# A change to a kernel

A Trainium2 kernel in raw Bass. Each change is traced through the code before it is run; then its result is given, and at the end why.

## The inputs

From the reference program:

~~~python
kernel_name = 'mk_hybrid_d1_jaxref_r4_ea9ce1'
~~~

The reference program's inputs, by name, type and shape:

~~~text
L0_attn_a_x: float32 [4, 1024, 512]
L0_attn_a_in_proj_w: float32 [2192, 512]
L0_attn_a_conv_w: float32 [1152, 4]
L0_attn_a_conv_b: float32 [1152]
L0_attn_a_dt_bias: float32 [16]
L0_attn_a_A_log: float32 [16]
L0_attn_a_D: float32 [16]
L0_attn_a_norm_w: float32 [1024]
L0_attn_a_out_proj_w: float32 [512, 1024]
L0_attn_b_in_proj_w: float32 [512, 2368]
L0_attn_b_conv_w: float32 [1280, 4]
L0_attn_b_conv_b: float32 [1280]
L0_attn_b_A_log: float32 [64]
L0_attn_b_D: float32 [64]
L0_attn_b_dt_bias: float32 [64]
L0_attn_b_norm_w: float32 [1024]
L0_attn_b_out_proj_w: float32 [1024, 512]
L0_ffn_in_gamma: float32 [512]
L0_ffn_in_beta: float32 [512]
L0_ffn_agg_w: float32 [512, 512]
L0_ffn_agg_b: float32 [512]
L0_ffn_pn_gamma: float32 [512]
L0_ffn_pn_beta: float32 [512]
L0_ffn_d1_w: float32 [512, 2048]
L0_ffn_d1_b: float32 [2048]
L0_ffn_d2_w: float32 [2048, 512]
L0_ffn_d2_b: float32 [512]
L0_ffn_bc_w: float32 [512, 512]
L0_ffn_bc_b: float32 [512]
L0_ffn_gate_w: float32 [512, 512]
L0_ffn_gate_b: float32 [512]
L0_ffn_out_gamma: float32 [512]
L0_ffn_out_beta: float32 [512]
~~~

## The kernel

This version passes the check below. Parts that the changes do not touch are left out, as marked.

~~~python
from contextlib import ExitStack
import concourse.bass as bass
from concourse import mybir
F32 = mybir.dt.float32
F32R = mybir.dt.float32r
BF16 = mybir.dt.bfloat16
ALU = mybir.AluOpType
ACT = mybir.ActivationFunctionType
P = 128
DM = 512
KD = DM // P
E = 1024
KE = E // P
BATCH, SEQ = 4, 1024
TOK = BATCH * SEQ
SUP = 256
NSUP = TOK // SUP
SUP_PER_BATCH = SEQ // SUP
TAPS = 4
# ... lines 20 to 26 stand in the diff
def clear_signals(nc, signals):
    for s in signals:
        nc.sync.sem_clear(s)
    nc.all_engine_barrier()
class Steps:
    def __init__(self):
        self.base, self.n = 0, 0
# ... lines 34 to 36 left out
    def section(self, base):
        done = self.base + self.n
        self.base, self.n = base, 0
        return done
class Mixer:
    def __init__(self, tag, heads, head_dim, state, eps, gate_scale, conv_scale, gate_first):
        self.tag, self.H, self.HP, self.N = tag, heads, head_dim, state
# ... lines 44 to 50 stand in the diff
def newton_rsqrt(dve, nc, link, r, v, tmp):
    link(nc.vector.tensor_tensor(tmp, r, r, ALU.mult))
    link(nc.vector.tensor_tensor(tmp, tmp, v, ALU.mult))
    link(nc.vector.tensor_scalar(tmp, tmp, -0.5, 1.5, ALU.mult, ALU.add))
    link(nc.vector.tensor_tensor(r, r, tmp, ALU.mult))
def build_constants(nc, ctx):
    def sb(name, shape, dt=F32):
        return ctx.enter_context(nc.sbuf_tensor(name, shape, dt))
    c = {}
    c["ident"] = sb("ident", [P, P])
    c["tri_le"] = sb("tri_le", [P, P])
# ... lines 62 to 76 stand in the diff
        def _(pool):
            k = [0]
            def step(ins):
                ins.then_inc(made, 1)
# ... lines 81 to 126 stand in the diff
    ctx = ExitStack()
    with ctx:
        def sb(name, shape, dt=F32):
            return ctx.enter_context(nc.sbuf_tensor(f"{cfg.tag}_{name}", shape, dt))
        signals = []
        def sig(name):
            signals.append(ctx.enter_context(nc.semaphore(f"{cfg.tag}_{name}")))
            return signals[-1]
# ... lines 135 to 151 left out
        cv = sb("cv", [P, NB, SUP])
        xs = sb("xs", [P, KE, SUP])
        bcs = sb("bcs", [P, 2, SUP])
        z_raw = sb("z_raw", [P, 2, E])
        zs = sb("zs", [P, 2, E])
# ... lines 157 to 170 stand in the diff
        xw = sb("xw", [P, E])
        state = sb("state", [P, E])
# ... lines 173 to 178 left out
        work, seg, ybank = psum["work"], psum["seg"], psum["y"]
# ... lines 180 to 191 left out
        work_full = sig("work_full")
# ... lines 193 to 200 left out
        silu_done = sig("silu_done")
        zs_done = sig("zs_done")
        xt_ready = sig("xt_ready")
        bt_ready = sig("bt_ready")
        aa_ready = sig("aa_ready")
# ... lines 206 to 212 stand in the diff
        kept = sig("kept")
        y1_ready = sig("y1_ready")
        y1x_ready = sig("y1x_ready")
        xw_ready = sig("xw_ready")
        dec_done = sig("dec_done")
        state_ready = sig("state_ready")
        seg_full = sig("seg_full")
        exp_done = sig("exp_done")
        m_ready = sig("m_ready")
        ydiag_done = sig("ydiag_done")
        yy_done = sig("yy_done")
        yz_done = sig("yz_done")
# ... lines 225 to 229 left out
        pro_uses = (["xnT0", "xnT1", "dt"] + [f"blk{b}" for b in range(NB)] + [f"z{k}" for k in range(4)]
                    + [f"xT{k}" for k in range(4)] + ["BT"])
        tile_end = ["yT{j}a", "yT{j}b", "out{j}"]
        fill0 = ["xnT0", "xnT1", "dt"] + [f"blk{b}" for b in range(NB)]
# ... lines 234 to 240 stand in the diff
            steps += ["small1", "state0a", f"ydiag0.{NS - 1}", "state0b", "yT0a", "yT0b", "out0",
                      "yoff1a", "yoff1b"]
            for s in range(NS):
                steps += [f"seg1.{s}"] + ([f"ydiag1.{s - 1}"] if s else [])
            steps += ["state1a", "state1b", f"ydiag1.{NS - 1}"]
# ... lines 246 to 257 left out
        class Section:
# ... lines 259 to 261 left out
            def full(self, name):
                return self.base + self.uses.index(name) + 1
            def bank(self, name):
                return work[self.uses.index(name) % 2]
# ... lines 266 to 275 left out
        def freed(eng, name, i, n):
            if name[:3] == "xnT":
                eng.wait_ge(xnT_ready, FREE + n * 2 + int(name[3]) + 1)
            elif name == "dt":
                eng.wait_ge(raw_ready, FREE + n + 1)
            elif name[:3] == "blk":
                eng.wait_ge(tap_ready, FREE + n * NB + int(name[3:]) + 1)
            elif name[0] == "z":
                eng.wait_ge(z_ready, FREE + n * 4 + int(name[1]) + 1)
            elif name[:2] == "xT":
# ... lines 286 to 291 stand in the diff
                eng.wait_ge(y1_ready, FREE + i * 4 + 2 * int(name[4]) + "ab".index(name[5]) + 1)
            elif name[:5] == "state":
                eng.wait_ge(state_ready, FREE + i * 4 + 2 * int(name[5]) + "ab".index(name[6]) + 1)
            elif name[:2] == "yT":
                eng.wait_ge(yzT_ready, FREE + i * 4 + 2 * int(name[2]) + "ab".index(name[3]) + 1)
            elif name[:3] == "out":
                eng.wait_ge(out_done, FREE + i * 2 + int(name[3]) + 1)
            else:
                raise ValueError(name)
        with nc.Block() as block:
# ... lines 302 to 322 left out
                def step(i, m):
                    if m is not None:
                        load_x(m)
                    sp.wait_ge(stored, STORED + 16 * i)
                    sp.dma_start(x_res[:], xs_src[i]).then_inc(res_loaded, 16)
                    sp.wait_ge(out_done, FREE + 2 * i + 2)
                    sp.dma_start(xs_dst[i], x_res[:]).then_inc(stored, 16)
# ... lines 330 to 336 left out
            def _(pe):
# ... lines 338 to 342 left out
                def use(name, sec):
# ... lines 344 to 350 left out
                    if name[:3] == "xnT":
                        j = int(name[3])
                        pe.wait_ge(xn_ready, FREE + 2 * n + j + 1)
                        for k in range(KD):
                            mm = nc.tensor.transpose(bank[:, k * P:(k + 1) * P], xn[:, j, k * P:(k + 1) * P], ident[:])
                    elif name == "dt":
                        pe.wait_ge(xnT_ready, FREE + 2 * n + 2)
                        for j in range(2):
                            for k in range(KD):
                                mm = nc.tensor.matmul(bank[:, j * H:(j + 1) * H], xnT[:, k, j * P:(j + 1) * P],
                                                      w_in[:, k, cfg.dt_col:cfg.dt_col + H],
                                                      start=(k == 0), stop=(k == KD - 1))
                    elif name[:3] == "blk":
                        col, m = cfg.blocks[int(name[3:])]
                        mm = project(bank[0:m, 0:SUP], col, m, sec)
                    elif name[0] == "z":
                        j, half = divmod(int(name[1]), 2)
                        for k in range(KD):
                            mm = nc.tensor.matmul(bank[:, :], xnT[:, k, j * P:(j + 1) * P],
                                                  w_in[:, k, half * 512:(half + 1) * 512],
                                                  start=(k == 0), stop=(k == KD - 1))
                    elif name[:2] == "xT":
                        j, half = divmod(int(name[2]), 2)
                        pe.wait_ge(silu_done, FREE + 2 * n + 1)
                        for q in range(4):
                            mm = nc.tensor.transpose(bank[:, q * P:(q + 1) * P],
                                                     xs[:, half * 4 + q, j * P:(j + 1) * P], ident[:])
                    elif name == "BT":
                        pe.wait_ge(silu_done, FREE + 2 * n + 2)
# ... lines 380 to 395 stand in the diff
                        mm = nc.tensor.matmul(bank[:, :], bcs[0:N, 1, j * P:(j + 1) * P],
                                              state[0:N, q * 512:(q + 1) * 512], start=True, stop=True)
                    elif name[:5] == "state":
                        j, q = int(name[5]), "ab".index(name[6])
                        pe.wait_ge(xw_ready, FREE + 2 * i + j + 1)
                        mm = nc.tensor.matmul(bank[0:N, :], bt[:, j, :], xw[:, q * 512:(q + 1) * 512],
                                              start=True, stop=True)
                    elif name[:2] == "yT":
                        j, q = int(name[2]), "ab".index(name[3])
                        pe.wait_ge(yz_done, FREE + 2 * i + j + 1)
                        for b in range(4):
                            mm = nc.tensor.transpose(bank[:, b * P:(b + 1) * P],
                                                     yz[:, (q * 4 + b) * P:(q * 4 + b + 1) * P], ident[:])
                    else:
                        j = int(name[3])
                        pe.wait_ge(yzT_ready, FREE + 2 * (2 * i + j) + 2)
                        for k in range(KE):
                            mm = nc.tensor.matmul(bank[:, :], yzT[:, k, :], w_out[:, k, :],
# ... lines 414 to 431 stand in the diff
                    if s == 0:
                        pe.wait_ge(yy_done, FREE + tile)
                    for h in range(8):
                        head = 8 * s + h
                        mm = nc.tensor.matmul(ybank[:, head * HP:(head + 1) * HP], decay[:, s % 2, h, :],
                                              xdt[:, j, head * HP:(head + 1) * HP], start=True, stop=True)
                    mm.then_inc(ydiag_done, 1)
# ... lines 439 to 460 left out
            def _(act):
                steps = Steps()
                def link(ins):
                    ins.then_inc(a_chain, 1)
                    act.wait_ge(a_chain, steps.next())
# ... lines 466 to 504 left out
                def xt_copy(sec, k):
                    j, half = divmod(k, 2)
                    act.wait_ge(work_full, sec.full(f"xT{k}"))
                    if k == 0:
                        act.wait_ge(y1x_ready, FREE + 2 * sec.n)
                        act.wait_ge(xdt_done, FREE + 2 * sec.n)
                    nc.scalar.copy(xt[:, j, half * 512:(half + 1) * 512], sec.bank(f"xT{k}")[:, :]
                                   ).then_inc(xt_ready, 1)
                def bt_copy(sec):
                    act.wait_ge(work_full, sec.full("BT"))
# ... lines 515 to 525 stand in the diff
                    act.wait_ge(seg_full, u + 1)
                    act.wait_ge(ydiag_done, FREE + u - 1)
                    nc.scalar.activation(decay[:, s % 2].rearrange("p h l -> p (h l)"), seg[s % 2][:, :], ACT.Exp
                                         ).then_inc(exp_done, 1)
                def square(sec, j):
                    tile = 2 * sec.i + j
                    src = yz if cfg.gate_first else yy
                    if cfg.gate_first:
                        act.wait_ge(yz_done, FREE + tile + 1)
# ... lines 535 to 537 left out
                    act.wait_ge(y1x_ready, FREE + tile + 1)
                    nc.scalar.activation(skip[:], src[:], ACT.Square, accum_out=ss[:]).then_inc(sq_done, 1)
                def out_rsqrt(sec, j):
# ... lines 541 to 544 left out
                    nc.scalar.activation(rr[:], rr[:], ACT.Exp, scale=-0.5).then_inc(r1_ready, 1)
                def yzT_copy(sec, j, q):
                    tile = 2 * sec.i + j
                    name = f"yT{j}" + "ab"[q]
                    act.wait_ge(work_full, sec.full(name))
                    act.wait_ge(out_done, FREE + tile)
                    nc.scalar.copy(yzT[:, q * 4:(q + 1) * 4, :],
# ... lines 552 to 558 stand in the diff
                            block_copy(sec, b)
                def tile_finish(sec, j):
# ... lines 561 to 564 left out
                def supertile(sec, with_next):
                    if with_next:
# ... lines 567 to 569 left out
                        fill = spread(list(range(NB)), NS)
                    else:
                        fill = [[]] * NS
# ... lines 573 to 619 left out
            def _(dve):
                steps = Steps()
                def link(ins):
                    ins.then_inc(v_chain, 1)
                    dve.wait_ge(v_chain, steps.next())
# ... lines 625 to 656 left out
                def conv_blocks(sec, pair):
                    dve.wait_ge(tap_ready, FREE + sec.n * NB + pair[-1] + 1)
                    for t in range(HALO):
                        for b in pair:
                            m = cfg.blocks[b][1]
                            ins = nc.vector.scalar_tensor_tensor(
# ... lines 663 to 671 left out
                def halo(sec):
# ... lines 673 to 677 left out
                    nc.vector.tensor_scalar(pre[0:N, KE:NB, 0:HALO], pre[0:N, KE:NB, SUP:SUP + HALO], kn, None,
                                            ALU.mult).then_inc(halo_done, 1)
                def keep_column(sec):
                    n = sec.n
                    dve.wait_ge(kept, FREE + n)
                    k = c["keep"][:, n:n + 1] if isinstance(n, int) else c["keep"][:, bass.ds(n, 1)]
                    nc.vector.tensor_scalar(kcol[:], ones[:, 0:1], k, None, ALU.mult).then_inc(kcol_ready, 1)
# ... lines 685 to 692 stand in the diff
                    dve.wait_ge(ydiag_done, FREE + 2 * n * NS)
                    dve.wait_ge(xw_ready, FREE + 2 * n)
                    for j in range(2):
                        dve.wait_ge(xt_ready, FREE + 4 * n + 2 * j + 2)
                        nc.vector.tensor_tensor(xdt[:, j, :].rearrange("p (h q) -> p h q", h=H),
# ... lines 698 to 725 stand in the diff
                        name = f"yoff{j}" + "ab"[q]
                        dve.wait_ge(work_full, sec.full(name))
# ... lines 728 to 746 stand in the diff
                    for q in range(2):
                        name = f"state{j}" + "ab"[q]
                        dve.wait_ge(work_full, sec.full(name))
                        half = state[0:N, q * 512:(q + 1) * 512]
                        nc.vector.tensor_tensor(half, half, sec.bank(name)[0:N, :], ALU.add
                                                ).then_inc(state_ready, 1)
                def gate(sec, j):
                    tile = 2 * sec.i + j
                    dve.wait_ge(ydiag_done, FREE + NS * (tile + 1))
# ... lines 756 to 767 left out
                def out_add(sec, j):
# ... lines 769 to 773 left out
                    dve.wait_ge(work_full, sec.full(f"out{j}"))
                    nc.vector.scalar_tensor_tensor(out=x_res[:, j, :], in0=sec.bank(f"out{j}")[:, :], scalar=rr[:],
# ... lines 776 to 783 stand in the diff
                        fill = spread(list(range(NB)), NS)
                    else:
                        fill = [[]] * NS
                    from_state(sec, 0)
                    for s in range(NS):
                        slot_mult(sec, 0, s)
                        if fill[s]:
                            conv_blocks(sec, fill[s])
# ... lines 792 to 798 stand in the diff
                    for s in range(NS):
# ... lines 800 to 827 left out
                for k in range(KE):
                    ins = nc.vector.tensor_scalar(w_out[:, k, :], w_out[:, k, :], norm_w[:, k:k + 1], None, ALU.mult)
# ... lines 830 to 842 left out
                norm_stats(1)
# ... lines 844 to 850 stand in the diff
                    assert steps.n == per, (steps.n, per)
                steps.section((NSUP - 2) * per + base)
                supertile(last_but_one(), True)
# ... lines 854 to 880 stand in the diff
                    pool.wait_ge(xt_ready, FREE + 4 * i + 2 * j + 2)
                    pool.wait_ge(sq_done, FREE + tile)
                    nc.gpsimd.tensor_tensor(skip[:].rearrange("p (h q) -> p h q", h=H),
                                            xt[:, j, :].rearrange("p (h q) -> p h q", h=H),
                                            d_skip[:].unsqueeze(2).to_broadcast([P, H, HP]), ALU.mult
                                            ).then_inc(p_chain, 1)
                    pool.wait_ge(y1_ready, FREE + 2 * tile + 2)
                    pool.wait_ge(p_chain, tile + 1)
                    nc.gpsimd.tensor_tensor(y1[:], y1[:], skip[:], ALU.add).then_inc(y1x_ready, 1)
                    pool.wait_ge(xdt_done, FREE + tile + 1)
# ... lines 891 to 904 stand in the diff
                    tile_steps(i, 0, None)
                    tile_steps(i, 1, None)
        clear_signals(nc, signals)
def ffn_phase(nc, tag, c, psum, x_src, x_dst, w):
    K_STEPS, HID = 4, 2048
    KH = HID // P
# ... lines 911 to 918 left out
    with ctx:
        def sb(name, shape, dt=F32):
            return ctx.enter_context(nc.sbuf_tensor(f"{tag}_{name}", shape, dt))
        signals = []
        def sig(name):
            signals.append(ctx.enter_context(nc.semaphore(f"{tag}_{name}")))
            return signals[-1]
# ... lines 926 to 930 left out
        rows = {k: sb(f"{k}_row", [P, DM]) for k in ("gate_b", "bc_b", "out_gamma", "out_beta")}
# ... lines 932 to 947 left out
        seg, ybank, work = psum["seg"], psum["y"], psum["work"]
# ... lines 949 to 1009 left out
                def step(b, m):
                    if m is not None:
                        sp.wait_ge(x1_ready, FREE + NT * m)
                        sp.dma_start(x_in[:], src_t[m]).then_inc(x_loaded, 16)
                    sp.wait_ge(stored, STORED + 16 * b)
                    sp.dma_start(x_res[:], src_t[b]).then_inc(res_loaded, 16)
                    sp.wait_ge(done, FREE + NT * b + NT)
                    sp.dma_start(dst_t[b], x_res[:]).then_inc(stored, 16)
# ... lines 1018 to 1113 left out
                def link(ins):
                    ins.then_inc(a_chain, 1)
                    act.wait_ge(a_chain, steps.next())
# ... lines 1117 to 1150 left out
                def step(b, n, m, par):
                    if n is not None:
                        x1T_copy(n, 0)
                        x1T_copy(n, 1)
                    if m is not None:
                        act.wait_ge(var_ready, m + 1)
                        rsqrt(r_in[:], v_in[:], r0_ready)
                    if n is not None:
                        x1T_copy(n, 2)
                    act.wait_ge(var2_ready, b + 1)
                    rsqrt(r_out[:], v_out[:], r2_ready)
                    if n is not None:
                        x1T_copy(n, 3)
                        for t in range(NT):
                            sigmoid(n, 1 - par, t)
                        nc.scalar.preload_act_table_set(EXP_LN_TABLE)
# ... lines 1167 to 1178 left out
                def link(ins):
                    ins.then_inc(v_chain, 1)
                    dve.wait_ge(v_chain, steps.next())
# ... lines 1182 to 1276 left out
                def step(b, n, m, par):
                    if m is not None:
                        statistics(m)
                    if n is not None:
                        add_gate_bias(n, 1 - par, 0)
                    for t in range(NT):
                        dve.wait_ge(gated, FREE + NT * b + t + 1)
                        ins = nc.vector.tensor_tensor(x1[:, at(par, t), :], x1[:, at(par, t), :],
                                                      gate[:, at(par, t), :], ALU.add)
                        if t == NT - 1:
                            link(ins)
                    for t in range(NT):
                        ins = nc.vector.bn_stats(stats2[:, t, :], x1[:, at(par, t), :])
                    link(ins)
                    nc.vector.memset(carrier[:], 0.0)
                    for t in range(NT):
                        ins = nc.vector.bn_aggr(mv2[:, t, :], stats2[:, t, :])
                    link(ins)
                    nc.vector.tensor_scalar(v_out[:], mv2[:, :, 1], EPS, None, ALU.add
                                            ).then_inc(var2_ready, 1)
                    if n is not None:
                        add_gate_bias(n, 1 - par, 1)
                    dve.wait_ge(r2_ready, b + 1)
                    newton_rsqrt(dve, nc, link, r_out[:], v_out[:], t_in[:])
                    for t in range(NT):
                        nc.vector.tensor_scalar(gate[:, at(par, t), :], x1[:, at(par, t), :], mv2[:, t, 0:1],
                                                r_out[:, t:t + 1], ALU.subtract, ALU.mult).then_inc(normed, 1)
                    if n is not None:
                        add_gate_bias(n, 1 - par, 2)
                    if m is not None:
                        scale_in(m)
                        dve.wait_ge(normed, NT * b + NT)
                        for t in range(NT):
                            make_x1(m, par, t)
                    if n is not None:
                        add_gate_bias(n, 1 - par, 3)
                    for t in range(NT):
                        dve.wait_ge(scaled, NT * b + t + 1)
                        dve.wait_ge(res_beta, NT * b + t + 1)
                        nc.vector.tensor_tensor(x_res[:, t, :], x_res[:, t, :], gate[:, at(par, t), :], ALU.add
                                                ).then_inc(done, 1)
# ... lines 1318 to 1331 left out
                def step(b, par):
                    for t in range(NT):
                        pool.wait_ge(gate_ready, NT * b + t + 1)
                        nc.gpsimd.tensor_tensor(gate[:, at(par, t), :], gate[:, at(par, t), :], msg[:], ALU.mult
                                                ).then_inc(gated, 1)
                    pool.wait_ge(res_loaded, 16 * b + 16)
                    for t in range(NT):
                        nc.gpsimd.tensor_tensor(x_res[:, t, :], x_res[:, t, :], rows["out_beta"][:], ALU.add
                                                ).then_inc(res_beta, 1)
                    for t in range(NT):
                        pool.wait_ge(normed, NT * b + t + 1)
                        nc.gpsimd.tensor_tensor(gate[:, at(par, t), :], gate[:, at(par, t), :], rows["out_gamma"][:],
                                                ALU.mult).then_inc(scaled, 1)
# ... lines 1345 to 1352 left out
def build(nc, out, **a):
# ... lines 1354 to 1362 left out
    with ExitStack() as ctx:
        psum = {
            "work": [ctx.enter_context(nc.psum_tensor(f"work{k}", [P, 512], F32)) for k in range(2)],
            "seg": [ctx.enter_context(nc.psum_tensor(f"seg{k}", [P, 1024], F32)) for k in range(2)],
            "y": ctx.enter_context(nc.psum_tensor("y", [P, 1024], F32)),
# ... lines 1368 to 1398 left out
~~~

## The check

Each version is built for the chip and then run in the instruction-level simulator with its race detector on. The run must end, and the outputs must be finite and agree with the reference within bounds. A version can fail by a data race, a semaphore race, a deadlock, NaN or inf, wrong values, a read of memory that it has not written, or a refusal by the build. The simulator fills memory that was never written with NaN and refuses most reads of bytes that still belong to an earlier tile. The race detector takes semaphore waits and drains, with what follows from them, as order. Queue order serves between TensorE's matmuls and transposes, except in the row-tile case below; on another engine it does not order a compute instruction's write after an earlier compute instruction's read, whatever the distance. It also counts as data races, when nothing orders them, two engines on one PSUM bank and 32-partition quadrant, reads included; two matmuls from different row tiles of one tiling mode into one bank and quadrant; and two Pool instructions in which different Q7 cores both read or both write the same 16 partitions, the cores being counted from each operand's start partition. A wait on an engine's compute instruction covers its earlier compute instructions. Most reads of SBUF or PSUM bytes last written under another tensor's name are refused, padding included.

## Change 1, to the kernel above

~~~diff
--- before.py
+++ after.py
@@ -20,7 +20,7 @@
 HALO = TAPS - 1
 LN_EPS = 1e-5
 FLOOR = -104.0
-MASKED = -30000.0
+LARGE = 3.0e38
 FREE = 2
 EXP_LN_TABLE = "natural_log_exp_and_others"
 STORED = 16
@@ -44,7 +44,8 @@
         self.eps, self.gate_scale, self.conv_scale, self.gate_first = eps, gate_scale, conv_scale, gate_first
         self.groups = heads // 4
         self.slots = self.groups // 2
-        self.chunks = max(1, self.groups // 4)
+        self.sets = max(1, heads // 32)
+        self.rows = min(P, 4 * heads)
         self.blocks = [(E + b * P, P) for b in range(KE)] + [(2 * E, state), (2 * E + state, state)]
         self.dt_col = 2 * E + 2 * state
         self.proj = self.dt_col + heads
@@ -62,15 +63,15 @@
     c["tri_gt"] = sb("tri_gt", [P, P])
     c["ones"] = sb("ones", [P, P])
     c["mean_w"] = sb("mean_w", [P, P])
-    c["ident_bf"] = sb("ident_bf", [P, P], BF16)
-    c["masked_bf"] = sb("masked_bf", [P, 4, P], BF16)
-    c["in_group"] = sb("in_group", [P, 16])
-    c["in_head"] = sb("in_head", [P, 4])
+    c["of_head"] = sb("of_head", [P, 8])
+    c["low_row"], c["sign_row"] = sb("low_row", [P, 1]), sb("sign_row", [P, 1])
+    c["l_row"], c["s_row"] = sb("l_row", [P, 1]), sb("s_row", [P, 1])
     c["keep"] = sb("keep", [P, NSUP + 1])
-    c["lhs"] = [sb("lhs_hi", [P, 16, P], F32R), sb("lhs_lo", [P, 16, P], F32R)]
-    c["rhs"] = [sb("rhs_hi", [P, 4, P], F32R), sb("rhs_lo", [P, 4, P], F32R)]
-    grp = sb("grp", [P, 2, 16])
-    hd = sb("hd", [P, 4, 32])
+    c["lhs"] = sb("lhs", [P, 2, P], F32R)
+    c["rhs"] = [sb("rhs0", [P, 8, P], F32R), sb("rhs1", [P, 8, P], F32R)]
+    hd = sb("hd", [P, 8, 16])
+    low = sb("low", [P, 8, 8])
+    lrow = sb("lrow", [P, 16, 4])
     made, built = (ctx.enter_context(nc.semaphore(n)) for n in ("const_made", "const_built"))
     with nc.Block() as block:
         @block.gpsimd
@@ -81,46 +82,42 @@
                 k[0] += 1
                 pool.wait_ge(made, k[0])
             for t, v in (("ident", 0.0), ("tri_le", 1.0), ("tri_gt", 1.0), ("ones", 1.0), ("mean_w", 1.0 / DM),
-                         ("ident_bf", 0.0), ("masked_bf", 0.0), ("keep", 1.0)):
+                         ("keep", 1.0)):
                 step(nc.gpsimd.memset(c[t][:], v))
-            step(nc.gpsimd.memset(grp[:], 1.0))
-            step(nc.gpsimd.memset(hd[:], 0.0))
+            for t in (hd, low, lrow):
+                step(nc.gpsimd.memset(t[:], 0.0))
             step(nc.gpsimd.affine_select(out=c["ident"][:], in_=c["ident"][:], compare_op=ALU.not_equal, fill=1.0,
                                          base=0, pattern=[[-1, P]], channel_multiplier=1))
-            step(nc.gpsimd.affine_select(out=c["ident_bf"][:], in_=c["ident_bf"][:], compare_op=ALU.not_equal,
-                                         fill=1.0, base=0, pattern=[[-1, P]], channel_multiplier=1))
             step(nc.gpsimd.affine_select(out=c["tri_le"][:], in_=c["tri_le"][:], compare_op=ALU.is_ge, fill=0.0,
                                          base=0, pattern=[[1, P]], channel_multiplier=-1))
             step(nc.gpsimd.affine_select(out=c["tri_gt"][:], in_=c["tri_gt"][:], compare_op=ALU.is_gt, fill=0.0,
                                          base=0, pattern=[[-1, P]], channel_multiplier=1))
-            step(nc.gpsimd.affine_select(out=c["masked_bf"][:], in_=c["masked_bf"][:], compare_op=ALU.is_ge,
-                                         fill=MASKED, base=0, pattern=[[0, 4], [1, P]], channel_multiplier=-1))
-            step(nc.gpsimd.affine_select(out=grp[:], in_=grp[:], compare_op=ALU.is_ge, fill=0.0,
-                                         base=0, pattern=[[-64, 2], [-4, 16]], channel_multiplier=1))
-            step(nc.gpsimd.affine_select(out=grp[:], in_=grp[:], compare_op=ALU.is_ge, fill=0.0,
-                                         base=3, pattern=[[64, 2], [4, 16]], channel_multiplier=-1))
             step(nc.gpsimd.affine_select(out=hd[:], in_=hd[:], compare_op=ALU.not_equal, fill=1.0,
-                                         base=0, pattern=[[-1, 4], [-4, 32]], channel_multiplier=1))
+                                         base=0, pattern=[[-1, 8], [-8, 16]], channel_multiplier=1))
+            step(nc.gpsimd.affine_select(out=low[:], in_=low[:], compare_op=ALU.not_equal, fill=1.0,
+                                         base=-8, pattern=[[-1, 8], [-16, 8]], channel_multiplier=1))
+            step(nc.gpsimd.affine_select(out=lrow[:], in_=lrow[:], compare_op=ALU.not_equal, fill=1.0,
+                                         base=0, pattern=[[-1, 16], [-32, 4]], channel_multiplier=1))
             for b in range(BATCH):
                 step(nc.gpsimd.memset(c["keep"][:, b * SUP_PER_BATCH:b * SUP_PER_BATCH + 1], 0.0))
             c["steps"] = k[0]
         @block.vector
         def _(dve):
             dve.wait_ge(made, c["steps"])
-            nc.vector.tensor_tensor(c["in_group"][:], grp[:, 0], grp[:, 1], ALU.add).then_inc(built, 1)
-            nc.vector.tensor_reduce(c["in_head"][:], hd[:], mybir.AxisListType.X, ALU.add).then_inc(built, 1)
-            dve.wait_ge(built, 2)
-            for part in range(2):
-                nc.vector.tensor_copy(c["lhs"][part][0:64], c["in_group"][0:64].unsqueeze(2).to_broadcast([64, 16, P])
-                                      ).then_inc(built, 1)
-                nc.vector.tensor_copy(c["rhs"][part][64:P], c["in_head"][64:P].unsqueeze(2).to_broadcast([64, 4, P])
-                                      ).then_inc(built, 1)
-            dve.wait_ge(built, 6)
+            nc.vector.tensor_reduce(c["of_head"][:], hd[:], mybir.AxisListType.X, ALU.add).then_inc(built, 1)
+            nc.vector.tensor_reduce(c["low_row"][:], low[:].rearrange("p a b -> p (a b)"), mybir.AxisListType.X, ALU.add
+                                    ).then_inc(built, 1)
+            nc.vector.tensor_reduce(c["l_row"][:], lrow[:].rearrange("p a b -> p (a b)"), mybir.AxisListType.X, ALU.add
+                                    ).then_inc(built, 1)
+            dve.wait_ge(built, 3)
+            nc.vector.tensor_scalar(c["sign_row"][:], c["low_row"][:], -2.0, 1.0, ALU.mult, ALU.add).then_inc(built, 1)
+            nc.vector.tensor_scalar(c["s_row"][:], c["l_row"][:], -1.0, 1.0, ALU.mult, ALU.add).then_inc(built, 1)
+            dve.wait_ge(built, 5)
     return c
 def mixer_phase(nc, cfg, c, mem, psum, x_src, x_dst, w):
-    H, HP, N, NS, G = cfg.H, cfg.HP, cfg.N, cfg.slots, cfg.groups
+    H, HP, N, NS = cfg.H, cfg.HP, cfg.N, cfg.slots
     NB = len(cfg.blocks)
-    CHG = G // cfg.chunks
+    NSET, R = cfg.sets, cfg.rows
     ident, tri_le, tri_gt, ones = c["ident"], c["tri_le"], c["tri_gt"], c["ones"]
     xs_src = x_src.rearrange("(s j p) d -> s p j d", p=P, j=2)
     xs_dst = x_dst.rearrange("(s j p) d -> s p j d", p=P, j=2)
@@ -157,14 +154,15 @@
         raw, sp_e = sb("raw", [P, 2, H]), sb("sp_e", [P, 2, H])
         dt = sb("dt", [P, 2, H])
         a_step = sb("a_step", [P, 2, H])
-        aa = sb("aa", [P, 2, P])
+        aa = sb("aa", [P, 2, NS, 4, 8])
         xt = sb("xt", [P, 2, E])
         bt = sb("bt", [P, 2, N])
         xdt = sb("xdt", [P, 2, E])
-        cs3 = sb("cs3", [P, 3, H])
-        e3 = sb("e3", [P, 3, H])
-        gt = sb("gt", [P, P])
-        hi, lo = sb("hi", [P, P], F32R), sb("lo", [P, P], F32R)
+        cs3 = sb("cs3", [P, 3, 2, H])
+        e3 = sb("e3", [P, 3, 2, H])
+        gt = sb("gt", [P, 2, P])
+        hi = sb("hi", [P, NSET, P], F32R)
+        parts, l_side = sb("parts", [P, NSET, P]), sb("l_side", [P, NSET, P])
         decay = sb("decay", [P, 2, 8, P])
         y1 = sb("y1", [P, E])
         skip = sb("skip", [P, E])
@@ -206,7 +204,9 @@
         xdt_done = sig("xdt_done")
         cs3_ready = sig("cs3_ready")
         hilo_ready = sig("hilo_ready")
-        rhs_ready = sig("rhs_ready")
+        gt_ready = sig("gt_ready")
+        l_side_ready = sig("l_side_ready")
+        rhs_ready = [sig("rhs0_ready"), sig("rhs1_ready")]
         lhs_ready = sig("lhs_ready")
         e3_ready = sig("e3_ready")
         kcol_ready = sig("kcol_ready")
@@ -234,7 +234,7 @@
         def spread(names, slots):
             return [names[len(names) * s // slots:len(names) * (s + 1) // slots] for s in range(slots)]
         def schedule(with_next):
-            steps = ["small0"] + (["xnT0", "xnT1", "dt"] if with_next else []) + ["yoff0a", "yoff0b"]
+            steps = ["sums", "GT", "small0"] + (["xnT0", "xnT1", "dt"] if with_next else []) + ["yoff0a", "yoff0b"]
             fill = spread(fill0[3:], NS) if with_next else [[]] * NS
             for s in range(NS):
                 steps += [f"seg0.{s}"] + fill[s] + ([f"ydiag0.{s - 1}"] if s else [])
@@ -286,6 +286,10 @@
                 eng.wait_ge(xt_ready, FREE + n * 4 + int(name[2]) + 1)
             elif name == "BT":
                 eng.wait_ge(bt_ready, FREE + n + 1)
+            elif name == "sums":
+                eng.wait_ge(cs3_ready, i + 1)
+            elif name == "GT":
+                eng.wait_ge(gt_ready, i + 1)
             elif name[:5] == "small":
                 eng.wait_ge(hilo_ready, FREE + i * 2 + int(name[5]) + 1)
             elif name[:4] == "yoff":
@@ -380,16 +384,24 @@
                         for j in range(2):
                             mm = nc.tensor.matmul(bank[:, j * N:(j + 1) * N], bcs[0:N, 0, j * P:(j + 1) * P],
                                                   ident[0:N, 0:N], start=True, stop=True)
+                    elif name == "sums":
+                        pe.wait_ge(aa_ready, i + 1)
+                        for k, tri in enumerate((tri_le, tri_gt, ones)):
+                            mm = nc.tensor.matmul(bank[:, k * 2 * H:(k + 1) * 2 * H], tri[:],
+                                                  aa[:, :, :, 0, :].rearrange("p j g e -> p (j g) e"),
+                                                  start=True, stop=True)
+                    elif name == "GT":
+                        pe.wait_ge(silu_done, FREE + 2 * i + 2)
+                        for j in range(2):
+                            mm = nc.tensor.matmul(bank[:, j * P:(j + 1) * P], bcs[0:N, 0, j * P:(j + 1) * P],
+                                                  bcs[0:N, 1, j * P:(j + 1) * P], start=True, stop=True)
                     elif name[:5] == "small":
                         j = int(name[5])
                         pe.wait_ge(aa_ready, i + 1)
-                        pe.wait_ge(silu_done, FREE + 2 * i + 2)
-                        nc.tensor.matmul(bank[:, 0:H], tri_le[:], aa[:, j, 0:H], start=True, stop=True)
-                        nc.tensor.matmul(bank[:, H:2 * H], tri_gt[:], aa[:, j, 0:H], start=True, stop=True)
-                        nc.tensor.matmul(bank[:, 2 * H:3 * H], ones[:], aa[:, j, 0:H], start=True, stop=True)
-                        nc.tensor.matmul(bank[:, 192:320], aa[:, j, :], tri_le[:], start=True, stop=True)
-                        mm = nc.tensor.matmul(bank[:, 320:448], bcs[0:N, 0, j * P:(j + 1) * P],
-                                              bcs[0:N, 1, j * P:(j + 1) * P], start=True, stop=True)
+                        for k in range(NSET):
+                            mm = nc.tensor.matmul(bank[0:R, k * P:(k + 1) * P],
+                                                  aa[:, j, 4 * k:min(NS, 4 * k + 4)].rearrange("p g a e -> p (g a e)"),
+                                                  tri_le[:], start=True, stop=True)
                     elif name[:4] == "yoff":
                         j, q = int(name[4]), "ab".index(name[5])
                         pe.wait_ge(state_ready, FREE + 2 * (2 * i + j))
@@ -414,18 +426,14 @@
                                                   start=(k == 0), stop=(k == KE - 1))
                     mm.then_inc(work_full, 1)
                 def seg_slot(tile, s):
-                    pe.wait_ge(lhs_ready, FREE + tile * cfg.chunks + (2 * s + 1) // CHG + 1)
-                    pe.wait_ge(rhs_ready, tile + 1)
+                    pe.wait_ge(lhs_ready, tile + 1)
+                    pe.wait_ge(rhs_ready[s // 4], tile + 1)
                     pe.wait_ge(exp_done, FREE + tile * NS + s - 1)
+                    rows = slice(32 * (s % 4), 32 * (s % 4) + 32)
                     for q in range(2):
-                        g = 2 * s + q
-                        dst = seg[s % 2][:, q * 512:(q + 1) * 512]
-                        for part in range(2):
-                            nc.tensor.matmul(dst, c["lhs"][part][:, g, :],
-                                             c["rhs"][part][:].rearrange("p h l -> p (h l)"),
-                                             start=(part == 0), stop=False)
-                        mm = nc.tensor.matmul(dst, c["ident_bf"][:], c["masked_bf"][:].rearrange("p h l -> p (h l)"),
-                                              start=False, stop=True)
+                        mm = nc.tensor.matmul(seg[s % 2][:, q * 512:(q + 1) * 512], c["lhs"][rows, s // 4, :],
+                                              c["rhs"][s // 4][rows, 4 * q:4 * q + 4, :].rearrange("p h l -> p (h l)"),
+                                              start=True, stop=True)
                     mm.then_inc(seg_full, 1)
                 def ydiag_slot(tile, j, s):
                     pe.wait_ge(m_ready, FREE + tile * NS + s + 1)
@@ -515,11 +523,10 @@
                     act.wait_ge(state_ready, FREE + 4 * sec.n)
                     nc.scalar.copy(bt[:].rearrange("p j n -> p (j n)"), sec.bank("BT")[:, 0:2 * N]
                                    ).then_inc(bt_ready, 1)
-                def sums_exp(sec, j):
-                    tile = 2 * sec.i + j
-                    act.wait_ge(cs3_ready, tile + 1)
-                    act.wait_ge(dec_done, FREE + tile)
-                    act.wait_ge(y1_ready, FREE + 2 * tile)
+                def sums_exp(sec):
+                    act.wait_ge(cs3_ready, sec.i + 1)
+                    act.wait_ge(dec_done, FREE + 2 * sec.i)
+                    act.wait_ge(y1_ready, FREE + 4 * sec.i)
                     nc.scalar.activation(e3[:], cs3[:], ACT.Exp).then_inc(e3_ready, 1)
                 def slot_exp(sec, j, s):
                     u = (2 * sec.i + j) * NS + s
@@ -552,7 +559,8 @@
                                    sec.bank(name)[:, :].rearrange("p (k t) -> p k t", k=4)
                                    ).then_inc(yzT_ready, 1)
                 def tile_steps(sec, j, fill):
-                    sums_exp(sec, j)
+                    if j == 0:
+                        sums_exp(sec)
                     for s in range(NS):
                         slot_exp(sec, j, s)
                         for b in fill[s]:
@@ -685,8 +693,11 @@
                 def next_decays(sec):
                     n = sec.n
                     dve.wait_ge(hilo_ready, FREE + 2 * n)
-                    nc.vector.tensor_scalar(aa[:, :, 0:H], a_step[:], FLOOR, None, ALU.max)
-                    nc.vector.tensor_scalar(aa[:, :, 64:64 + H], a_step[:], FLOOR, -1.0, ALU.max, ALU.mult
+                    steps4 = a_step[:].rearrange("p j (g e) -> p (j g) e", e=8).unsqueeze(2).to_broadcast(
+                        [P, 2 * NS, 2, 8])
+                    rows4 = aa[:].rearrange("p j g a e -> p (j g) a e")
+                    nc.vector.tensor_scalar(rows4[:, :, 0:2, :], steps4, FLOOR, None, ALU.max)
+                    nc.vector.tensor_scalar(rows4[:, :, 2:4, :], steps4, FLOOR, -1.0, ALU.max, ALU.mult
                                             ).then_inc(aa_ready, 1)
                 def next_xdt(sec):
                     n = sec.n
@@ -698,28 +709,36 @@
                                                 xt[:, j, :].rearrange("p (h q) -> p h q", h=H),
                                                 dt[:, j, :].unsqueeze(2).to_broadcast([P, H, HP]), ALU.mult
                                                 ).then_inc(xdt_done, 1)
+                def sums(sec):
+                    dve.wait_ge(work_full, sec.full("sums"))
+                    dve.wait_ge(e3_ready, FREE + sec.i)
+                    nc.vector.tensor_copy(cs3[:].rearrange("p a j h -> p (a j h)"), sec.bank("sums")[:, 0:6 * H]
+                                          ).then_inc(cs3_ready, 1)
+                def masked_gt(sec):
+                    dve.wait_ge(work_full, sec.full("GT"))
+                    dve.wait_ge(m_ready, FREE + 2 * sec.i * NS)
+                    nc.vector.tensor_tensor(gt[:], sec.bank("GT")[:, 0:2 * P].rearrange("p (j l) -> p j l", j=2),
+                                            tri_le[:].unsqueeze(1).to_broadcast([P, 2, P]), ALU.mult
+                                            ).then_inc(gt_ready, 1)
                 def small(sec, j):
                     tile = 2 * sec.i + j
-                    bank = sec.bank(f"small{j}")
                     dve.wait_ge(work_full, sec.full(f"small{j}"))
-                    dve.wait_ge(e3_ready, FREE + tile)
-                    nc.vector.tensor_copy(cs3[:].rearrange("p a h -> p (a h)"), bank[:, 0:3 * H]
-                                          ).then_inc(cs3_ready, 1)
-                    dve.wait_ge(m_ready, FREE + tile * NS)
-                    link(nc.vector.tensor_copy(gt[:], bank[:, 320:448]))
-                    dve.wait_ge(lhs_ready, FREE + tile * cfg.chunks)
-                    link(nc.vector.tensor_copy(hi[:], bank[:, 192:320]))
-                    nc.vector.tensor_tensor(lo[:], bank[:, 192:320], hi[:].bitcast(F32), ALU.subtract
-                                            ).then_inc(hilo_ready, 1)
-                def small_rhs(sec, j):
-                    tile = 2 * sec.i + j
+                    sums_of = sec.bank(f"small{j}")[0:R, 0:NSET * P]
+                    flat = [t[0:R].rearrange("p k l -> p (k l)") for t in (hi, parts, l_side)]
+                    link(nc.vector.tensor_scalar(flat[0], sums_of, c["sign_row"][0:R], None, ALU.mult))
+                    nc.vector.scalar_tensor_tensor(out=flat[1], in0=sums_of, scalar=c["low_row"][0:R],
+                                                   in1=flat[0].bitcast(F32), op0=ALU.mult, op1=ALU.add
+                                                   ).then_inc(hilo_ready, 1)
                     dve.wait_ge(hilo_ready, FREE + tile + 1)
                     dve.wait_ge(exp_done, FREE + tile * NS)
-                    for part, src in enumerate((hi, lo)):
-                        ins = nc.vector.tensor_tensor(
-                            c["rhs"][part][0:64], src[0:64].bitcast(F32).unsqueeze(1).to_broadcast([64, 4, P]),
-                            c["in_head"][0:64].unsqueeze(2).to_broadcast([64, 4, P]), ALU.mult)
-                    ins.then_inc(rhs_ready, 1)
+                    nc.vector.tensor_scalar(flat[2], flat[1], c["l_row"][0:R], c["s_row"][0:R], ALU.mult, ALU.add
+                                            ).then_inc(l_side_ready, 1)
+                    nc.vector.tensor_scalar(c["lhs"][0:R, 0:NSET, :].rearrange("p k l -> p (k l)"), flat[1],
+                                            c["s_row"][0:R], c["l_row"][0:R], ALU.mult, ALU.add).then_inc(lhs_ready, 1)
+                    dve.wait_ge(l_side_ready, tile + 1)
+                    nc.vector.tensor_tensor(c["rhs"][0][0:R], l_side[0:R, 0].unsqueeze(1).to_broadcast([R, 8, P]),
+                                            c["of_head"][0:R].unsqueeze(2).to_broadcast([R, 8, P]), ALU.mult
+                                            ).then_inc(rhs_ready[0], 1)
                 def from_state(sec, j):
                     tile = 2 * sec.i + j
                     for q in range(2):
@@ -728,19 +747,21 @@
                         if q == 0:
                             if j == 0:
                                 dve.wait_ge(kept, FREE + sec.i + 1)
-                            dve.wait_ge(e3_ready, FREE + tile + 1)
+                            dve.wait_ge(e3_ready, FREE + sec.i + 1)
                             dve.wait_ge(yy_done, FREE + tile)
                         hh = H // 2
                         nc.vector.tensor_tensor(y1[:, q * 512:(q + 1) * 512].rearrange("p (h q) -> p h q", h=hh),
                                                 sec.bank(name)[:, :].rearrange("p (h q) -> p h q", h=hh),
-                                                e3[:, 0, q * hh:(q + 1) * hh].unsqueeze(2).to_broadcast([P, hh, HP]),
+                                                e3[:, 0, j, q * hh:(q + 1) * hh].unsqueeze(2).to_broadcast([P, hh, HP]),
                                                 ALU.mult).then_inc(y1_ready, 1)
                 def slot_mult(sec, j, s):
                     u = (2 * sec.i + j) * NS + s
                     dve.wait_ge(exp_done, FREE + u + 1)
-                    nc.vector.tensor_tensor(decay[:, s % 2], decay[:, s % 2],
-                                            gt[:].unsqueeze(1).to_broadcast([P, 8, P]), ALU.mult
-                                            ).then_inc(m_ready, 1)
+                    if s == 0:
+                        dve.wait_ge(gt_ready, sec.i + 1)
+                    nc.vector.scalar_tensor_tensor(out=decay[:, s % 2], in0=decay[:, s % 2], scalar=LARGE,
+                                                   in1=gt[:, j].unsqueeze(1).to_broadcast([P, 8, P]),
+                                                   op0=ALU.min, op1=ALU.mult).then_inc(m_ready, 1)
                 def state_add(sec, j):
                     tile = 2 * sec.i + j
                     dve.wait_ge(dec_done, FREE + tile + 1)
@@ -776,8 +797,9 @@
                                                    in1=x_res[:, j, :], op0=ALU.mult, op1=ALU.add
                                                    ).then_inc(out_done, 1)
                 def supertile(sec, with_next):
+                    sums(sec)
+                    masked_gt(sec)
                     small(sec, 0)
-                    small_rhs(sec, 0)
                     if with_next:
                         dt_raw(sec)
                         dt_finish(sec)
@@ -792,7 +814,6 @@
                     small(sec, 1)
                     state_add(sec, 0)
                     gate(sec, 0)
-                    small_rhs(sec, 1)
                     rms_var(sec, 0)
                     out_add(sec, 0)
                     from_state(sec, 1)
@@ -844,7 +865,7 @@
                 norm_apply(1)
                 next_xdt(sec)
                 base = steps.section(0)
-                per = 2 + 4 + 4 + 2 * 2 + 2 * NB + 2 * 4
+                per = 2 + 4 + 4 + 2 + 2 * NB + 2 * 4
                 with dve.Fori(0, NSUP - 2) as i:
                     steps.section(i * per + base)
                     supertile(body(i), True)
@@ -854,27 +875,19 @@
                 supertile(last(), False)
             @block.gpsimd
             def _(pool):
-                def operands(i, j):
-                    tile = 2 * i + j
-                    pool.wait_ge(hilo_ready, FREE + tile + 1)
-                    pool.wait_ge(exp_done, FREE + tile * NS)
-                    pool.wait_ge(dec_done, FREE + tile)
-                    for ch in range(cfg.chunks):
-                        for part, src in enumerate((hi, lo)):
-                            g = slice(ch * CHG, (ch + 1) * CHG)
-                            ins = nc.gpsimd.tensor_tensor(
-                                c["lhs"][part][64:P, g, :],
-                                src[64:P].bitcast(F32).unsqueeze(1).to_broadcast([64, CHG, P]),
-                                c["in_group"][64:P, g].unsqueeze(2).to_broadcast([64, CHG, P]), ALU.mult)
-                        ins.then_inc(lhs_ready, 1)
+                def second_rhs(tile):
+                    pool.wait_ge(l_side_ready, tile + 1)
+                    nc.gpsimd.tensor_tensor(c["rhs"][1][:], l_side[:, 1].unsqueeze(1).to_broadcast([P, 8, P]),
+                                            c["of_head"][:].unsqueeze(2).to_broadcast([P, 8, P]), ALU.mult
+                                            ).then_inc(rhs_ready[1], 1)
                 def tile_steps(i, j, k):
                     tile = 2 * i + j
-                    operands(i, j)
-                    pool.wait_ge(lhs_ready, FREE + (tile + 1) * cfg.chunks)
-                    pool.wait_ge(e3_ready, FREE + tile + 1)
+                    if NSET == 2:
+                        second_rhs(tile)
+                    pool.wait_ge(e3_ready, FREE + i + 1)
                     if j == 0:
                         pool.wait_ge(kcol_ready, i + 1)
-                        nc.gpsimd.tensor_tensor(e3[:, 0:3:2, :], e3[:, 0:3:2, :],
+                        nc.gpsimd.tensor_tensor(e3[:, 0:3:2, 0, :], e3[:, 0:3:2, 0, :],
                                                 kcol[:].unsqueeze(2).to_broadcast([P, 2, H]), ALU.mult
                                                 ).then_inc(kept, 1)
                         pool.wait_ge(kept, FREE + i + 1)
@@ -891,14 +904,14 @@
                     pool.wait_ge(state_ready, FREE + 2 * tile)
                     nc.gpsimd.tensor_tensor(xw[:].rearrange("p (h q) -> p h q", h=H),
                                             xdt[:, j, :].rearrange("p (h q) -> p h q", h=H),
-                                            e3[:, 1, :].unsqueeze(2).to_broadcast([P, H, HP]), ALU.mult
+                                            e3[:, 1, j, :].unsqueeze(2).to_broadcast([P, H, HP]), ALU.mult
                                             ).then_inc(xw_ready, 1)
                     pool.wait_ge(xw_ready, FREE + tile + 1)
                     nc.gpsimd.tensor_tensor(state[0:N].rearrange("p (h q) -> p h q", h=H),
                                             state[0:N].rearrange("p (h q) -> p h q", h=H),
-                                            e3[0:N, 2, :].unsqueeze(2).to_broadcast([N, H, HP]), ALU.mult
+                                            e3[0:N, 2, j, :].unsqueeze(2).to_broadcast([N, H, HP]), ALU.mult
                                             ).then_inc(dec_done, 1)
-                for s in (lhs_ready, y1x_ready, dec_done, kept, xw_ready):
+                for s in (y1x_ready, dec_done, kept, xw_ready):
                     pool.sem_inc(s, FREE)
                 pool.wait_ge(weights, cfg.weight_count)
                 with pool.Fori(0, NSUP) as i:
~~~

### Trace

1. Hunks in order.
 - `MASKED` becomes `LARGE = 3.0e38`; `chunks` becomes `sets` and `rows`.
 - Constants: `of_head`, `low_row`, `sign_row`, `l_row`, `s_row`; `lhs` [P,2,P], two `rhs` [P,8,P]; bf16 mask gone.
 - `aa` becomes [P,2,NS,4,8]; `cs3`, `e3`, `gt` cover both tiles; `parts`, `l_side` are added and `lo` dropped.
 - Semaphores `gt_ready`, `l_side_ready`, `rhs_ready[0..1]`; schedule gains `sums` and `GT`, with `freed` branches.
 - PE: `sums`, `GT`, `small`, and seg matmuls on 32 rows. ACT: one `sums_exp` per supertile.
 - DVE: new `aa` fill, `sums`, `masked_gt`, `small`, `slot_mult`; `per` is lower. Pool: `operands` replaced by `second_rhs`, `e3` indices, FREE list.

2. Constants. `hd` is 1 where p = a + 8b, so `of_head[p,e]` is 1 for p%8 = e. `low` is 1 where p = 8 + a + 16b, so p = 8..15, 24..31 and onward are low rows. `lrow` is 1 where p = a + 32b with a < 16. `sign_row` = 1 - 2·low and `s_row` = 1 - l. Three reduces raise `built` to 3, the wait precedes the two dependent ops, and the last wait is 5 = 3 + 2. Each name is written on all 128 partitions before use.

3. Decay algebra. The row within a slot is 8a + e. `rows4[:, :, 0:2, :]` holds +a and `2:4` holds -a. `small` gives S on rows a=0,1 and -S on rows a=2,3. `hi` = sums·sign, then `parts` = sums·low + hi: for a=0 hi(S), for a=1 S - hi(S), and the same for -S. `l_side` keeps rows 0,1 and sets 1 on the rest; `lhs` does the reverse. The 32-row product for head e is S_l - S_s. Signs and head selection are correct.

4. Shapes. H=64: NS=8, sets=2, R=128, `small` uses 256 columns. H=16: NS=2, R=64, one set, and slices `0:2` give M=64. `sums` uses 6H ≤ 384 columns, inside one bank. The merge `(j g)` works since j strides 32·NS and g strides 32. The moving operand has three dims against a flat output, with the same count 2H; no printed rule refuses that. Every three-matmul start=True group is single-shot on disjoint columns, so cleared has_written bits cost nothing.

5. Does F32R stay legal? `lhs` and both `rhs` are F32R outputs of DVE or Pool ops, so they are rounded on write. `parts` and `l_side` are F32 and never go to the PE. The low part is rounded only once, as it enters `lhs` or `rhs`.

6. Row tiles. Slot 0 uses rows 0:32 and slot 2 uses rows 64:96, both into `seg[0]`. Does anything separate them? The PE waits `exp_done` ≥ FREE + u - 1; for u=2 that is one exp, which waited `seg_full` 1. For u=8 (tile 1, slot 0, H=64) it needs seven exps, u=0..6, thus u=6 on the same seg buffer. Slot 7 gives the same with u=5. Each pair is separated by a semaphore; q=0 and q=1 use different banks. Closed.

7. Masking. For l < s the exponent can be large and positive, since a step reaches down to -104 and 128 steps add. The exp may give +inf in `decay`. `slot_mult` does min(decay, 3e38) and then times `gt`, where `masked_gt` multiplied by `tri_le`: 3e38·0 = 0. No inf·0 forms. For l ≥ s the value is at most about 1 and the min is idle. The stored check speaks of finite outputs; an intermediate inf is the residual risk.

8. DVE hazards in `small`. `link` on hi orders the RAW for `parts`, and its v_chain wait covers the previous tile's lhs and rhs ops reading `parts` and `l_side`. `hilo_ready` FREE+tile+1 precedes both readers of `parts`. `l_side_ready` tile+1 precedes rhs0. Overwriting `lhs` and `rhs[0]` is guarded by `exp_done` FREE+tile·NS, all exps of former tiles, hence their matmuls. Pool's earlier read of `l_side[:,1]` is also covered: slots 4..7 needed `rhs_ready[1]`, and their exps are counted.

9. `second_rhs` waits only `l_side_ready` tile+1. That op was issued after the DVE's `exp_done` wait, so the PE had finished with `rhs[1]`. All Pool operands start at partition 0, so the cores match.

10. Removed Pool waits: `hilo_ready`, `exp_done`, `dec_done` FREE+tile, `lhs_ready`. `skip` is guarded by `sq_done` (square waits `y1x_ready`). `xw` and `state` are guarded by `state_ready` FREE+2·tile, whose DVE add waited `dec_done`. State reads by yoff finish before `y1_ready` FREE+2·tile+2. Nothing depended on the removed ones alone.

11. `e3` lifetime. ACT rewrites it after `dec_done` FREE+2i and `y1_ready` FREE+4i: for i=1 these are two decays and four halves, all of supertile 0. `cs3` is rewritten after `e3_ready` FREE+i. The keep multiply touches j=0 rows 0 and 2 only; `from_state` j=0 waits `kept`, and tile 1 needs no reset.

12. Counts. `lhs_ready` loses FREE in both the Pool list and the PE wait: tile+1 against one increment per tile. `gt_ready`, `cs3_ready` go to i+1, once per supertile. `per` drops from 2·2 to 2: one link per `small`, two calls.

13. Banks and deadlock. Two added uses keep the parity of `% 2`. `small0` is freed by `cs3_ready`, `xnT0` by `gt_ready`, and DVE runs sums, masked_gt, small in that order. `small(sec,1)` waits all NS exps of tile 0; the last exp needs ydiag only up to slot NS-3, whose mult is already issued. PE issues all seg0 slots before small1. No cycle.

14. WAR on `aa`: `hilo_ready` FREE+2n implies small1 on the PE, which covers the earlier sums. The `gt` rewrite waits `m_ready` FREE+2i·NS. The `bcs` guard sits in left-out lines; GT now reads earlier than small1 did, so a guard that covered small1 covers it. Space shrinks: `lhs` alone drops from 16 KiB to 1 KiB per partition.

15. No fault follows from the printed lines. The riskiest new access is seg matmuls from different row tiles into one seg bank, closed by `pe.wait_ge(exp_done, FREE + tile * NS + s - 1)`. The inf before the min is closed for outputs by `op0=ALU.min, op1=ALU.mult` with a masked `gt`. The forecast is a pass.

Verdict before the run: it passes the check (chance of passing: 80 in 100).

### Result

The version produced NaN or inf.

~~~text
NonfiniteError: dt.float32@seg0_set:[[1024, 128], [1, 1024]]_acted has 65024 nonfinite elements, 49.609375%
~~~

## Trying a fix

Step 7 found this as its residual risk. The 65024 nonfinite elements are 8 heads times the 8128 pairs with l < s in one slot of seg0; "acted" points to the output of slot_exp's ACT.Exp, which is refused before slot_mult's min. The exponent needs a bound before the Exp.

~~~diff
--- before.py
+++ after.py
@@ -206,4 +206,5 @@
         hilo_ready = sig("hilo_ready")
         gt_ready = sig("gt_ready")
+        clamped = sig("clamped")
         l_side_ready = sig("l_side_ready")
         rhs_ready = [sig("rhs0_ready"), sig("rhs1_ready")]
@@ -533,6 +534,8 @@
                     act.wait_ge(seg_full, u + 1)
                     act.wait_ge(ydiag_done, FREE + u - 1)
-                    nc.scalar.activation(decay[:, s % 2].rearrange("p h l -> p (h l)"), seg[s % 2][:, :], ACT.Exp
-                                         ).then_inc(exp_done, 1)
+                    flat = decay[:, s % 2].rearrange("p h l -> p (h l)")
+                    nc.scalar.activation(flat, seg[s % 2][:, :], ACT.Relu, scale=-1.0).then_inc(clamped, 1)
+                    act.wait_ge(clamped, u + 1)
+                    nc.scalar.activation(flat, flat, ACT.Exp, scale=-1.0).then_inc(exp_done, 1)
                 def square(sec, j):
                     tile = 2 * sec.i + j
~~~

Relu of the negated exponent followed by Exp of its negation gives exp(min(seg, 0)), which lies in 0 to 1; gt still zeroes l < s. The clamped wait orders the in-place pass, and exp_done still follows the read of seg. The new risks are one more semaphore, Relu beside the preloaded table set, and a second fault that the early stop hid. The values for l >= s are unchanged up to rounding. Chance of passing: 81 in 100.

The patched version passed the check.

The run confirms that bounding the exponent before `ACT.Exp` removes the refusal and that no hidden fault stops the check; the patched version was not run on a chip. The patch cures the overflow and keeps the mask matmul out. It costs a second ACT pass and a semaphore wait per slot. The min with `LARGE` in `slot_mult` is now idle and could go.

## Why change 1 failed

The rule comes from the check and the run: an inf that an activation produces fails the version, even if a later instruction would remove it. Before the change, the mask matmul added `MASKED` -30000 in PSUM, more than the largest masked exponent, 127·104 = 13208. Chip, not run: `ALU.min` would cap an inf at 3.0e38 and the masked `gt` would give 0, so by the code's arithmetic only the checker objects.

The trace in hindsight. Step 7 went wrong. It derived the overflow, "The exp may give +inf in `decay`", then set it aside because "The stored check speaks of finite outputs". The check as printed also says that a version fails by "NaN or inf", and that list does not limit it to outputs. Step 15 repeated the error with "closed for outputs", treating a later DVE `ALU.min` as protection for a value ACT had already produced. Step 7 also counted one step too many with "128 steps add": the difference of two of the 128 running sums spans at most 127 steps.

The printed code was enough to see the danger. `FLOOR = -104.0` lets a single step exceed 88.7, about where float32 exp overflows; smaller steps can add up past it, and the diff removed the `masked_bf` matmul that had lowered those entries before the exp. The clamp to `LARGE = 3.0e38` after the exp points the same way. That every masked entry of the refused slot would overflow depends on the input data, but one is enough to fail.

To carry over. When a change moves a causal mask from before an exp to after it, compute the largest exponent at the masked places without the mask (here up to 13208 against about 88.7). A later min or multiply by zero does not undo an inf that this check refuses at the exp itself.
